# A change to a kernel

A Trainium2 kernel in Tile for eight cores. Each change is traced through the code before it is run; then its result is given, and at the end why.

## The inputs

From the reference program:

~~~python
kernel_name = 'mk_prb_d2_jaxref_r8_2454fa'
~~~

The reference program's inputs, by name, type and shape, before any split over the cores:

~~~text
L0_attn_x: bfloat16 [2, 1024, 128]
L0_attn_Wq: bfloat16 [128, 1024]
L0_attn_bq: bfloat16 [1024]
L0_attn_Wkv: bfloat16 [128, 256]
L0_attn_bkv: bfloat16 [256]
L0_attn_Wo: bfloat16 [1024, 128]
L0_ffn_router_w: bfloat16 [128, 14]
L0_ffn_w1: bfloat16 [14, 128, 256]
L0_ffn_b1: bfloat16 [14, 256]
L0_ffn_w2: bfloat16 [14, 256, 128]
L0_ffn_b2: bfloat16 [14, 128]
L1_attn_W_in: bfloat16 [128, 512]
L1_attn_W_delta: bfloat16 [256, 256]
L1_attn_b_delta: bfloat16 [256]
L1_attn_W_B: bfloat16 [256, 16]
L1_attn_W_C: bfloat16 [256, 16]
L1_attn_A_log: bfloat16 [256, 16]
L1_attn_D_param: bfloat16 [256]
L1_attn_W_out: bfloat16 [256, 128]
L1_ffn_gate_w: bfloat16 [8, 128]
L1_ffn_w1: bfloat16 [8, 512, 128]
L1_ffn_w2: bfloat16 [8, 128, 512]
~~~

## The kernel

This version passes the check below. Parts that the changes do not touch are left out, as marked.

~~~python
import math
import numpy as np
import ml_dtypes
import concourse.bass as bass
from concourse import mybir
F32 = mybir.dt.float32
BF = mybir.dt.bfloat16
ALU = mybir.AluOpType
ACTF = mybir.ActivationFunctionType
AX = mybir.AxisListType
GROUPS = [list(range(8))]
ALL = ("core_a", "core_b", "hbm")
ORDERED = {mybir.EngineType.PE, mybir.EngineType.Activation, mybir.EngineType.DVE, mybir.EngineType.Pool}
LNEXP = "natural_log_exp_and_others"
def input_shard_spec():
    return {
        "L0_attn_x": ("core_a", None, None),
        "L1_attn_W_delta": (None, ("core_b", "hbm")),
        "L1_attn_b_delta": (("core_b", "hbm"),),
        "L1_attn_A_log": (("core_b", "hbm"), None),
        "L1_attn_D_param": (("core_b", "hbm"),),
        "L1_ffn_w1": (ALL, None, None),
        "L1_ffn_w2": (ALL, None, None),
    }
# ... lines 25 to 37 left out
    mis = np.zeros((128, 248), np.float32)
# ... lines 39 to 42 left out
def kernel(tc, ins, outs):
    nc = tc.nc
    T = {k: nc.inline_tensor(v, name="tab_" + k) for k, v in _tables().items()}
    V, S, G, PE = nc.vector, nc.scalar, nc.gpsimd, nc.tensor
    sy = nc.sync
    out = outs[0]
    cbd = nc.dram_tensor("cbd", [8 * 256], BF)
    ohd = nc.dram_tensor("ohd", [14 * 256], BF)
    with tc.manual_schedule(engines=ORDERED), tc.tile_pool(name="w", bufs=1) as wp, tc.tile_pool(name="s", bufs=1) as sp, \
            tc.tile_pool(name="r", bufs=2) as rp, \
            tc.tile_pool(name="ps", bufs=5, space=bass.MemoryType.PSUM) as psp, \
            tc.tile_pool(name="pa", bufs=1, space=bass.MemoryType.PSUM) as pap:
        def ps(shape=(128, 512), dt=F32):
            return psp.tile(list(shape), dt, name="ps", tag="ps")
        j_sy = sy.partition_id() % 4
        b_pe = PE.partition_id() // 4
        j_v = V.partition_id() % 4
        j_g = G.partition_id() % 4
        def table(name):
            tc.keep_in_program_order(S.preload_act_table_set(name))
        table(LNEXP)
        def load(name, shape, src, eng=None):
            t = wp.tile(list(shape), BF, name=name)
# ... lines 66 to 68 left out
        xk = wp.tile([128, 2, 4, 128], BF, name="xk")
# ... lines 70 to 72 left out
        mis = load("mis", (128, 248), T["mis"][:, :], S)
# ... lines 74 to 76 left out
        own = wp.tile([128, 288], BF, name="own")
        sy.dma_start(out=own[:], in_=T["own"][bass.ds(j_sy, 1), :, :])
# ... lines 79 to 85 left out
        dpar = wp.tile([128, 1], BF, name="dpar")
        G.memset(dpar[:], 0.0)
        wout = wp.tile([128, 4, 128], BF, name="wout")
        wno = wp.tile([128, 2, 64], BF, name="wno")
        ident = mis[:, 0:128]
        mask = own[:, 256:288]
        eps = wp.tile([128, 1], F32, name="eps")
        V.memset(eps[:], 1e-5)
        nh = wp.tile([128, 1], F32, name="nh")
        V.memset(nh[:], -0.5)
        junk = wp.tile([128, 512], BF, name="junk")
        V.memset(junk[:], 0.0)
        warm = pap.tile([128, 512], F32, name="warm", tag="yp")
        for _ in range(9):
            PE.matmul(warm[:], lhsT=junk[:, 0:128], rhs=junk[:], start=True, stop=True)
        vv = sp.tile([128, 8, 132], BF, name="vv")
        V.memset(vv[:, :, 128:129], 1.0)
        identf = wp.tile([128, 128], F32, name="identf")
        G.tensor_copy(out=identf[:], in_=ident)
        rwf = sp.tile([128, 14], F32, name="rwf")
        G.tensor_copy(out=rwf[:], in_=rw[:])
        ohT = sp.tile([128, 256], BF, name="ohT")
        G.memset(ohT[:], 0.0)
        xo = sp.tile([128, 2, 128], BF, name="xo")
        for h in range(2):
            G.tensor_copy(out=xo[:, h, :], in_=xk[:, h, bass.ds(j_g, 1), :].rearrange("p o d -> p (o d)"))
        bkf = sp.tile([128, 1], F32, name="bkf")
        G.tensor_copy(out=bkf[:], in_=bk[:])
        bvf = sp.tile([128, 1], F32, name="bvf")
        G.tensor_copy(out=bvf[:], in_=bv[:])
        bqf = sp.tile([128, 8], F32, name="bqf")
        G.tensor_copy(out=bqf[:], in_=bq[:])
        mvk = sp.tile([128, 2, 4, 2], F32, name="mvk")
        rsk = sp.tile([128, 2, 4], F32, name="rsk")
        def ln_stats(xs, mv, nm):
            n = len(xs)
            st = sp.tile([128, n, 6], F32, name="st" + nm)
# ... lines 123 to 126 left out
        def rstd_act(h):
            S.activation(out=rsk[:, h, :], in_=mvk[:, h, :, 1], func=ACTF.Ln, bias=eps[:, 0:1])
            S.activation(out=rsk[:, h, :], in_=rsk[:, h, :], func=ACTF.Exp, scale=-0.5)
        def ln_apply(o, xin, mean, rs, eng=V):
            eng.tensor_scalar(out=o, in0=xin, scalar1=mean, scalar2=rs, op0=ALU.subtract, op1=ALU.mult)
        xnk = sp.tile([128, 2, 4, 128], BF, name="xnk")
        xnT = sp.tile([128, 1024], BF, name="xnT")
        kT = sp.tile([128, 1024], BF, name="kT")
        xno = sp.tile([128, 2, 128], F32, name="xno")
        xnoTf = sp.tile([128, 2, 128], F32, name="xnoTf")
        xnoT = sp.tile([128, 256], BF, name="xnoT")
        def ln_norm(h, eng):
            for g in range(4):
                ln_apply(xnk[:, h, g, :], xk[:, h, g, :], mvk[:, h, g, 0:1], rsk[:, h, g:g + 1], eng)
        def ln_T(h):
            tp = ps((128, 4, 128), BF)
            for g in range(4):
                PE.transpose(tp[:, g, :], xnk[:, h, g, :], ident)
            S.copy(out=xnT[:, h * 512:(h + 1) * 512].rearrange("d (p g) -> d g p", g=4), in_=tp[:])
        def k_mm(h):
            p = ps()
            sl = slice(h * 512, (h + 1) * 512)
            PE.matmul(p[:], lhsT=wkv[:, 0:128], rhs=xnT[:, sl], start=True, stop=False)
            PE.matmul(p[:], lhsT=ident, rhs=peT[:, sl], start=False, stop=True)
            S.activation(out=kT[:, sl], in_=p[:], func=ACTF.Identity, bias=bkf[:, 0:1])
        def v_mm(h):
            p = ps((128, 4, 128))
            for k in range(4):
                kb = 4 * h + k
                PE.matmul(p[:, k, :], lhsT=xnT[:, kb * 128:(kb + 1) * 128], rhs=wkv[:, 128:256], start=True, stop=True)
            S.copy(out=vv[:, 4 * h:4 * h + 4, 0:128], in_=p[:])
        qT = sp.tile([128, 8, 8, 32], BF, name="qT")
        def q_mm(hh, eng):
            p = ps((128, 2, 256))
            for k in range(2):
# ... lines 162 to 173 left out
        scale = 1.0 / math.sqrt(128)
        oT = sp.tile([128, 2, 8, 4, 32], BF, name="oT")
        zall = sp.tile([128, 4, 4], F32, name="zall")
        class Chunk:
# ... lines 178 to 190 left out
            def score(self, n=1):
                c = self.c
                for _ in range(n):
# ... lines 194 to 199 left out
                    pt = rp.tile([128, 512], BF, name="pt", tag="pt", bufs=6)
# ... lines 201 to 205 left out
            def pv(self, n=1):
                if self.oa is None:
                    self.oa = pap.tile([128, 4, 256], F32, name="oa", tag="oa")
                for _ in range(n):
                    kb, pt = self.pend.pop(0)
                    for blk in self.blocks(kb):
                        bank = blk // 2 * 2
                        self.left[bank] -= 1
                        PE.matmul(self.oa[:, blk, 0:129], lhsT=pt[:, blk * 128:(blk + 1) * 128], rhs=vv[:, kb, 0:129],
                                  start=bank not in self.seen, stop=self.left[bank] == 0)
                        self.seen.add(bank)
            def norm(self):
                rz = rp.tile([128, 4, 1], F32, name="rz", tag="rz")
                V.reciprocal(out=rz[:], in_=self.oa[:, :, 128:129])
                self.on = rp.tile([128, 4, 128], BF, name="on", tag="on")
                V.tensor_tensor(out=self.on[:], in0=self.oa[:, :, 0:128], in1=rz[:].to_broadcast([128, 4, 128]),
                                op=ALU.mult)
                V.tensor_copy(out=zall[:, self.c, :], in_=self.oa[:, :, 128])
            def flip(self):
                c = self.c
                p = ps((128, 4, 128), BF)
                for blk in range(4):
                    PE.transpose(p[:, blk, :], self.on[:, blk, :], ident)
                g0 = 2 * (c % 2)
                S.activation(out=oT[:, c // 2, :, g0:g0 + 2, :].rearrange("p h g r -> p g h r"),
                             in_=p[:].rearrange("p b (h r) -> p (b h) r", h=4).rearrange("p (g h) r -> p g h r", g=2),
                             func=ACTF.Identity, bias=bvf[:, 0:1])
        wr = sp.tile([128, 2], F32, name="wr")
        oh = sp.tile([128, 2, 14], F32, name="oh")
        ex = sp.tile([128, 2, 14], F32, name="ex")
        def route():
# ... lines 237 to 239 left out
            mx = sp.tile([128, 2, 1], F32, name="mx")
# ... lines 241 to 243 left out
        def route_w():
            sm = sp.tile([128, 2], F32, name="sm")
            for h in range(2):
                S.activation(out=ex[:, h, :], in_=ex[:, h, :], func=ACTF.Exp, accum_out=sm[:, h:h + 1])
            V.reciprocal(out=wr[:], in_=sm[:])
        def route_T():
            op = ps((14, 2, 128))
            for h in range(2):
                PE.transpose(op[:, h, :], oh[:, h, :], identf[:])
            V.tensor_copy(out=ohT[0:14, :], in_=op[:].rearrange("p a b -> p (a b)"))
            sy.dma_start(out=ohd[:].rearrange("(e t) -> e t", e=14), in_=ohT[0:14, :])
        msk = rp.tile([128, 16, 256], BF, name="msk", tag="dr")[:, 0:14, :]
        xm = rp.tile([128, 16, 256], BF, name="xm", tag="dr")
        def load_msk():
            sy.dma_start(out=msk.rearrange("p e t -> p (e t)"),
                         in_=ohd[:].rearrange("(o f) -> o f", o=1).to_broadcast([128, 14 * 256]))
        hid = []
        def masks(e):
            p = ps((128, 2, 256))
            for k in range(2):
                PE.matmul(p[:, k, :], lhsT=mis[:, e + k:e + k + 1].to_broadcast([128, 128]), rhs=ohT[:],
                          start=True, stop=True)
            V.tensor_tensor(out=xm[:, e:e + 2, :], in0=p[:], in1=xnoT[:].unsqueeze(1).to_broadcast([128, 2, 256]),
                            op=ALU.mult)
        def ffn0_in(e):
            if not hid:
                hid.append(pap.tile([128, 2, 256], F32, name="hid", tag="yp"))
            for k in range(2):
                for c in range(2):
                    PE.matmul(hid[0][:, c, :], lhsT=w10[:, e + k, c::2], rhs=xm[:, e + k, :],
                              start=(e + k + c == 0), stop=False)
            if e == 12:
                for c in range(2):
                    PE.matmul(hid[0][:, c, :], lhsT=b1[:, c::2], rhs=ohT[0:14, :], start=False, stop=c == 1)
        gm = [[sp.tile([128, 14, 128], BF, name=f"gm{c}{h}") for h in range(2)] for c in range(2)]
        gt = sp.tile([128, 2, 256], BF, name="gt")
        def ffn0_act():
            S.activation(out=gt[:], in_=hid[0][:], func=ACTF.Gelu)
        def ffn0_mask(c, h, eng):
            sl = slice(h * 128, (h + 1) * 128)
            eng.tensor_tensor(out=gm[c][h][:], in0=msk[:, :, sl],
                              in1=gt[:, c, sl].unsqueeze(1).to_broadcast([128, 14, 128]), op=ALU.mult)
        x1 = sp.tile([128, 2, 128], F32, name="x1")
        xn1Tf = sp.tile([128, 2, 128], F32, name="xn1Tf")
        xn1T = sp.tile([128, 2, 128], BF, name="xn1T")
        xall = [sp.tile([128, 8, 128], BF, name=f"xall{h}") for h in range(2)]
        xas = {}
        sms = {}
        def x1_moe(h, c):
            if c == 0:
                xas[h] = ps((128, 128))
            p = xas[h]
            for e in range(14):
                PE.matmul(p[:], lhsT=gm[c][h][:, e, :], rhs=w20[:, e, c, :], start=(e == 0 and c == 0), stop=False)
            if c == 1:
                PE.matmul(p[:], lhsT=ohT[0:14, h * 128:(h + 1) * 128], rhs=b2[:], start=False, stop=True)
        def x1_wo(h):
            pw = ps((128, 128))
            for k in range(8):
                PE.matmul(pw[:], lhsT=oT[:, h, k, :, :].rearrange("p g r -> p (g r)"), rhs=wo[:, k, :],
                          start=(k == 0), stop=(k == 7))
            xa = rp.tile([128, 128], F32, name="xa", tag="xa")
            V.tensor_tensor(out=xa[:], in0=pw[:], in1=xo[:, h, :], op=ALU.add)
            sms[h] = xa
        def x1_sum(h):
            V.scalar_tensor_tensor(out=x1[:, h, :], in0=xas[h][:], scalar=wr[:, h:h + 1], in1=sms[h][:],
                                   op0=ALU.mult, op1=ALU.add)
        def x1_norm(h):
            mv = sp.tile([128, 2], F32, name=f"mvx{h}")
            ln_stats([x1[:, h, :]], [mv[:]], f"x{h}")
            rs = sp.tile([128, 1], F32, name=f"rsx{h}")
            V.tensor_scalar(out=rs[:], in0=mv[:, 1:2], scalar1=1e-5, scalar2=None, op0=ALU.add)
            G.tensor_tensor(out=rs[:], in0=rs[:], in1=nh[:], op=ALU.pow)
            xn = rp.tile([128, 128], F32, name="xn1", tag="xn1")
            ln_apply(xn[:], x1[:, h, :], mv[:, 0:1], rs[:, 0:1])
            xas[h] = xn
        def x1_send(h):
            tp = ps((128, 128))
            PE.transpose(tp[:], xas[h][:], identf[:])
            V.tensor_copy(out=xn1T[:, h, :], in_=tp[:])
            with tc.collective(replica_groups=GROUPS, shared_outs=[xall[h][:]], sems=1) as cc:
                (recv,) = cc.sems
                cc.remote_dma_broadcast_einops(xall[h][:], xn1T[:, h, :], remote_sem=recv, repeat="R p f -> S p R f")
                cc.wait_inc(recv, 16, acquire=[xall[h][:]])
            S.copy(out=xn1Tf[:, h, :], in_=tp[:])
        wall = sp.tile([128, 8, 1024], BF, name="wall")
        def send_experts():
            wtp = ps((128, 8, 128), BF)
            for c in range(4):
                PE.transpose(wtp[:, c, :], we1[:, c, :], ident)
            for c in range(4):
                PE.transpose(wtp[:, 4 + c, :], we2[:, c::4], ident)
            wt = sp.tile([128, 1024], BF, name="wt")
            wtpf = wtp[:].rearrange("p a b -> p (a b)")
            S.copy(out=wt[:, 0:512], in_=wtpf[:, 0:512])
            S.copy(out=wt[:, 512:1024], in_=wtpf[:, 512:1024])
            with tc.collective(replica_groups=GROUPS, shared_outs=[wall[:]], sems=1, stream="w") as cc:
                (recv,) = cc.sems
                cc.remote_dma_broadcast_einops(wall[:], wt[:], remote_sem=recv, repeat="R p f -> S p R f")
                cc.wait_inc(recv, 16, acquire=[wall[:]])
        nA = sp.tile([128, 8], F32, name="nA")
        winh = sp.tile([128, 256], BF, name="winh")
        wnoh = sp.tile([128, 2, 64], BF, name="wnoh")
        wbr = sp.tile([128, 2, 8, 16], BF, name="wbr")
        wcr = sp.tile([128, 2, 8, 16], BF, name="wcr")
        dD = sp.tile([128, 64], BF, name="dD")
        sel = sp.tile([128, 64, 16], BF, name="sel")
        self_ = sel[:].rearrange("p d n -> p (d n)")
        def ssm_consts():
            S.activation(out=nA[:], in_=alog[:], func=ACTF.Exp)
            G.tensor_scalar(out=winh[:], in0=win[:], scalar1=0.5, scalar2=None, op0=ALU.mult)
            G.tensor_scalar(out=wnoh[:], in0=wno[:], scalar1=0.5, scalar2=None, op0=ALU.mult)
            G.tensor_copy(out=wbr[:], in_=wb[:].unsqueeze(2).to_broadcast([128, 2, 8, 16]))
            G.tensor_copy(out=wcr[:], in_=wc[:].unsqueeze(2).to_broadcast([128, 2, 8, 16]))
            G.tensor_tensor(out=dD[:], in0=mis[:, 0:64], in1=dpar[:, 0:1].to_broadcast([128, 64]), op=ALU.mult)
            G.tensor_scalar(out=nA[:], in0=nA[:], scalar1=-1.0, scalar2=None, op0=ALU.mult)
        G.tensor_copy(out=sel[:], in_=mis[:, 0:64].unsqueeze(2).to_broadcast([128, 64, 16]))
        dls = [sp.tile([128, 512], BF, name=f"dl{h}") for h in range(2)]
        for h in range(2):
            G.memset(dls[h][:], 0.0)
        st = {}
        def pre_u(h):
            rhs = xall[h][:].rearrange("p (b j) q -> p b q j", b=2)[:, bass.ds(b_pe, 1), :, :].rearrange(
                "p o q j -> p (o q) j")
            uT = rp.tile([128, 2, 512], BF, name="uT", tag="uT")
            uo = rp.tile([128, 512], BF, name="uo", tag="uo")
            if h == 1:
                table("silu_and_others")
            for c in range(3):
# ... lines 373 to 380 left out
                else:
                    th = rp.tile([128, 512], F32, name="th", tag="th", bufs=2)
# ... lines 383 to 386 left out
        def pre_delta(h):
            s = st[h]
            pd = ps()
            for c in range(2):
                PE.matmul(pd[0:64, :], lhsT=wdl[:, c, :], rhs=s["uT"][:, c, :], start=(c == 0), stop=(c == 1))
            e = rp.tile([64, 512], F32, name="spe", tag="spe")
            V.tensor_scalar(out=e[:], in0=pd[0:64, :], scalar1=bdl[:, 0:1], scalar2=40.0, op0=ALU.add, op1=ALU.min)
            S.activation(out=e[:], in_=e[:], func=ACTF.Exp)
            S.activation(out=e[:], in_=e[:], func=ACTF.Ln, bias=1.0)
            s["e"], s["pd"] = e, pd
        def pre_bc(h):
            s = st[h]
            bc = rp.tile([128, 2, 512], BF, name="bc", tag="bc")
            for q, w in enumerate((wbr, wcr)):
                p = ps()
                for c in range(2):
                    PE.matmul(p[:], lhsT=w[:, c, :, :].rearrange("p a b -> p (a b)"), rhs=s["uT"][:, c, :],
                              start=(c == 0), stop=(c == 1))
                S.copy(out=bc[:, q, :], in_=p[:])
            s["bc"] = bc
        def pre_du(h):
            s = st[h]
            dl = dls[h]
            V.scalar_tensor_tensor(out=dl[0:64, :], in0=s["pd"][0:64, :], scalar=bdl[:, 0:1], in1=s["e"][:], op0=ALU.add,
                                   op1=ALU.max)
            du = rp.tile([64, 512], BF, name="du", tag="du")
            V.tensor_tensor(out=du[:], in0=dl[0:64, :], in1=s["uo"][0:64, :], op=ALU.mult)
            dr = rp.tile([128, 8, 512], BF, name="dr", tag="dr")
            s.update(dl=dl, du=du, dr=dr)
            for i in range(2 if h == 0 else 0, 8):
                sy.dma_start(out=dr[:, i, :], in_=du[8 * i:8 * i + 8, :].unsqueeze(1).to_broadcast([8, 16, 512]))
        def pre_d(h):
            yp = pap.tile([128, 512], F32, name="yp", tag="yp")
            PE.matmul(yp[64:128, :], lhsT=dD[:], rhs=st[h]["uo"][:], start=True, stop=False)
            st[h]["yp"] = yp
        def tile_a(h, i):
            s = st[h]
            p = ps()
            PE.matmul(p[:], lhsT=self_[:, i * 128:(i + 1) * 128], rhs=s["dl"][:], start=True, stop=True)
            a = rp.tile([128, 512], F32, name="a", tag="a", bufs=4)
            S.activation(out=a[:], in_=p[:], func=ACTF.Exp, scale=nA[:, i:i + 1])
            if h == 0 and i < 2:
                p = ps()
                PE.matmul(p[:], lhsT=self_[0:64, i * 128:(i + 1) * 128], rhs=s["du"][:], start=True, stop=True)
                S.copy(out=s["dr"][:, i, :], in_=p[:])
            s[i] = a
        def tile_b(h, i):
            s = st[h]
            bb = rp.tile([128, 512], BF, name="bb", tag="bb", bufs=4)
            eng = V if h == 0 and i == 0 else G
            eng.tensor_tensor(out=bb[:], in0=s["dr"][:, i, :], in1=s["bc"][:, 0, :], op=ALU.mult)
            s[i] = (s[i], bb)
        def tile_scan(h, i):
            s = st[h]
            a, bb = s[i]
            hs = rp.tile([128, 512], BF, name="hs", tag="hs", bufs=9)
            V.tensor_tensor_scan(out=hs[:], data0=a[:], data1=bb[:],
                                 initial=0.0 if h == 0 else st[0]["hs"][i][:, 511:512], op0=ALU.mult, op1=ALU.add)
            s["hs"][i] = hs
            hc = rp.tile([128, 512], BF, name="hc", tag="hc", bufs=3)
            V.tensor_tensor(out=hc[:], in0=hs[:], in1=s["bc"][:, 1, :], op=ALU.mult)
            s[i] = hc
        def tile_y(h, i):
            PE.matmul(st[h]["yp"][64:128, :], lhsT=mis[:, 128 + 56 - 8 * i:128 + 120 - 8 * i], rhs=st[h][i][:],
                      start=False, stop=(i == 7))
        yT = [sp.tile([128, 4, 128], BF, name=f"yT{h}") for h in range(2)]
        yall = [sp.tile([128, 8, 512], BF, name=f"yall{h}") for h in range(2)]
        def mamba_out(h):
            s = st[h]
            V.tensor_tensor(out=yT[h][64:128, :, :].rearrange("p j q -> p q j"),
                            in0=s["yp"][64:128, :].rearrange("p (q j) -> p q j", j=4),
                            in1=s["uo"][64:128, :].rearrange("p (q j) -> p q j", j=4), op=ALU.mult)
            with tc.collective(replica_groups=GROUPS, shared_outs=[yall[h][64:128, :, :]], sems=1) as cc:
                (recv,) = cc.sems
                cc.remote_dma_broadcast_einops(yall[h][64:128, :, :], yT[h][64:128, :, :].rearrange("p j q -> p (j q)"),
                                               remote_sem=recv, repeat="R p f -> S p R f")
                cc.wait_inc(recv, 16, acquire=[yall[h][64:128, :, :]])
        cbT = sp.tile([8, 256], BF, name="cbT")
        cbr = sp.tile([128, 8, 256], BF, name="cbr")
        gwf = sp.tile([128, 8], F32, name="gwf")
        gst = {}
        def gate_w():
            gp = ps((128, 8), BF)
            PE.transpose(gp[:], gw[:], mis[0:8, 0:8])
            S.copy(out=gwf[:], in_=gp[:])
        def gate_a(h):
            lp = ps((128, 8))
            PE.matmul(lp[:], lhsT=xn1Tf[:, h, :], rhs=gwf[:], start=True, stop=True)
            lg = rp.tile([128, 8], F32, name="lg", tag="lg")
            S.copy(out=lg[:], in_=lp[:])
            gst[h] = lg
        def gate_b(h):
            lg = gst[h]
            t8 = rp.tile([128, 8], F32, name="t8", tag="t8")
            V.max(out=t8[:], in_=lg[:])
            ge = rp.tile([128, 8], F32, name="ge", tag="ge")
            V.tensor_scalar(out=ge[:], in0=lg[:], scalar1=t8[:, 1:2], scalar2=None, op0=ALU.is_ge)
            V.tensor_scalar(out=lg[:], in0=lg[:], scalar1=t8[:, 0:1], scalar2=None, op0=ALU.subtract)
            S.activation(out=lg[:], in_=lg[:], func=ACTF.Exp)
            gst[h] = (ge, lg)
        def gate_c(h):
            ge, lg = gst[h]
            V.tensor_tensor(out=ge[:], in0=ge[:], in1=lg[:], op=ALU.mult)
            sm = rp.tile([128, 1], F32, name="sm1", tag="sm1")
            V.reduce_sum(out=sm[:], in_=ge[:], axis=AX.X)
            V.reciprocal(out=sm[:], in_=sm[:])
            V.tensor_scalar(out=ge[:], in0=ge[:], scalar1=sm[:, 0:1], scalar2=None, op0=ALU.mult)
        def gate_d(h):
            op = ps((8, 128))
            PE.transpose(op[:], gst[h][0][:], identf[:])
            S.copy(out=cbT[:, h * 128:(h + 1) * 128], in_=op[:])
        xc = sp.tile([128, 8, 256], BF, name="xc")
        def moe_in():
            sy.dma_start(out=cbd[:].rearrange("(e t) -> e t", e=8), in_=cbT[:])
            sy.dma_start(out=cbr[:].rearrange("p e t -> p (e t)"),
                         in_=cbd[:].rearrange("(o f) -> o f", o=1).to_broadcast([128, 2048]))
        def moe_xc():
            V.tensor_tensor(out=xc[:], in0=cbr[:],
                            in1=xn1T[:].rearrange("p h q -> p (h q)").unsqueeze(1).to_broadcast([128, 8, 256]), op=ALU.mult)
        m1 = []
        hts = {}
        def moe_l1(e, half):
            p = ps((128, 2, 256))
            for c in range(2):
                k = half * 2 + c
                PE.matmul(p[:, c, :], lhsT=wall[:, e, k * 128:(k + 1) * 128], rhs=xc[:, e, :], start=True, stop=True)
            ht = rp.tile([128, 2, 256], BF, name="ht", tag="ht", bufs=3)
            S.activation(out=ht[:], in_=p[:], func=ACTF.Relu)
            hts[e, half] = ht
        def moe_l2(e, half):
            if not m1:
                m1.append(pap.tile([128, 2, 128], F32, name="m1", tag="oa"))
            for c in range(2):
                k = half * 2 + c
                for h in range(2):
                    PE.matmul(m1[0][:, h, :], lhsT=hts[e, half][:, c, h * 128:(h + 1) * 128],
                              rhs=wall[:, e, 512 + k * 128:512 + (k + 1) * 128],
                              start=(e == 0 and k == 0 and h == 0), stop=(e == 7 and k == 3 and h == 1))
        base = sp.tile([128, 256], BF, name="base")
        ball = sp.tile([128, 8, 256], BF, name="ball")
        def moe_out():
            V.tensor_tensor(out=base[:], in0=m1[0][:].rearrange("p a b -> p (a b)"),
                            in1=x1[:].rearrange("p a b -> p (a b)"), op=ALU.add)
            with tc.collective(replica_groups=GROUPS, shared_outs=[ball[:]], sems=1, stream="w") as cc:
                (recv,) = cc.sems
                cc.remote_dma_broadcast_einops(ball[:], base[:], remote_sem=recv, repeat="R p f -> S p R f")
                cc.wait_inc(recv, 16, acquire=[ball[:]])
        ov = out[:, :, :].rearrange("b (h q j) d -> b h q j d", h=2, j=4)
        bv4 = ball[:].rearrange("p (b j) (h d) -> p b h j d", b=2, h=2)
        def final(h, b, eng):
            p = ps((128, 4, 128))
            for j in range(4):
                for s in range(4):
                    PE.matmul(p[:, j, :], lhsT=yall[h][64:128, 4 * b + s, j * 128:(j + 1) * 128],
                              rhs=wout[64:128, s, :], start=(s == 0), stop=(s == 3 and eng is V))
                if eng is not V:
                    PE.matmul(p[:, j, :], lhsT=ident, rhs=ball[:, 4 * b + j, h * 128:(h + 1) * 128], start=False,
                              stop=True)
            ot = rp.tile([128, 4, 128], BF, name="ot", tag="ot", bufs=4)
            if eng is V:
                V.tensor_tensor(out=ot[:], in0=p[:], in1=bv4[:, b, h, :, :], op=ALU.add)
            else:
                S.copy(out=ot[:], in_=p[:])
            sy.dma_start(out=ov[b, h, :, :, :], in_=ot[:])
        def fill(n):
            w = pap.tile([128, 512], F32, name="warm", tag="yp")
            for _ in range(n):
                PE.matmul(w[:], lhsT=junk[:, 0:128], rhs=junk[:], start=True, stop=True)
        mvo = sp.tile([128, 2, 2], F32, name="mvo")
        rso = sp.tile([128, 2], F32, name="rso")
# ... lines 557 to 559 left out
        V.tensor_copy(out=mvo[:], in_=mvk[:, :, bass.ds(j_v, 1), :].rearrange("p h o s -> p h (o s)"))
        ln_norm(0, V)
        ln_T(0)
        V.tensor_copy(out=rso[:], in_=rsk[:, :, bass.ds(j_v, 1)].rearrange("p h o -> p (h o)"))
        tpos = []
        for k in range(2):
            ln_apply(xno[:, k, :], xo[:, k, :], mvo[:, k, 0:1], rso[:, k:k + 1])
            tpo = ps((128, 128))
            PE.transpose(tpo[:], xno[:, k, :], identf[:])
            tpos.append(tpo)
        for k in range(2):
            V.tensor_copy(out=xnoTf[:, k, :], in_=tpos[k][:])
            S.copy(out=xnoT[:, (1 - k) * 128:(2 - k) * 128], in_=tpos[1 - k][:])
        ln_norm(1, G)
        route()
        k_mm(0)
# ... lines 576 to 586 left out
        bdl = load("bdl", (64, 1), ins["L1_attn_b_delta"][:].rearrange("(d o) -> d o", o=1))
# ... lines 588 to 590 left out
        sy.dma_start(out=dpar[0:64, :], in_=ins["L1_attn_D_param"][:].rearrange("(d o) -> d o", o=1))
        sy.dma_start(out=wout[64:128, :, :], in_=ins["L1_attn_W_out"][:, :].rearrange("(j k) m -> k j m", j=4))
        gw = load("gw", (8, 128), ins["L1_ffn_gate_w"][:, :])
        c0, c1, c2, c3 = Chunk(0), Chunk(1), Chunk(2), Chunk(3)
# ... lines 595 to 612 left out
        ffn0_in(10)
        c1.score(1)
        c0.pv(2)
        ffn0_in(12)
        c1.score(2)
        c0.norm()
        ln_T(1)
        k_mm(1)
        route_w()
        c1.pv(2)
        c0.flip()
        table("gelu_and_others")
        ffn0_act()
        c1.pv(2)
        v_mm(1)
        c1.norm()
        ffn0_mask(0, 0, V)
        c1.flip()
        table("exp_and_others")
        ffn0_mask(1, 0, V)
        c2.score(2)
        x1_moe(0, 0)
        x1_wo(0)
        c2.score(1)
        x1_moe(0, 1)
        x1_sum(0)
        x1_norm(0)
        c2.pv(1)
        c2.score(1)
        c2.pv(1)
        c2.score(1)
        c2.pv(1)
        c2.score(1)
        x1_send(0)
        ssm_consts()
        ffn0_mask(0, 1, V)
        c3.score(1)
        c2.pv(3)
        c3.score(1)
        c2.norm()
        ffn0_mask(1, 1, V)
        c3.score(2)
        x1_moe(1, 0)
        c2.flip()
        c3.pv(1)
        for _ in range(4):
            c3.score(1)
            c3.pv(1)
        pre_u(0)
        c3.pv(3)
        pre_delta(0)
        c3.norm()
        x1_moe(1, 1)
        pre_bc(0)
        pre_du(0)
        tile_a(0, 0)
        tile_b(0, 0)
        c3.flip()
        tile_a(0, 1)
        tile_b(0, 1)
        pre_d(0)
        tile_scan(0, 0)
        tile_a(0, 2)
        tile_b(0, 2)
        x1_wo(1)
        x1_sum(1)
        x1_norm(1)
        tile_a(0, 3)
        tile_scan(0, 1)
        tile_y(0, 0)
        x1_send(1)
        tile_b(0, 3)
        tile_scan(0, 2)
        send_experts()
        tile_y(0, 1)
        gate_w()
        gate_a(0)
        tile_a(0, 4)
        tile_b(0, 4)
        gate_a(1)
        tile_scan(0, 3)
        gate_b(0)
        gate_b(1)
        tile_y(0, 2)
        tile_a(0, 5)
        tile_b(0, 5)
        tile_scan(0, 4)
        gate_c(0)
        gate_c(1)
        tile_y(0, 3)
        tile_a(0, 6)
        tile_b(0, 6)
        pre_u(1)
        gate_d(0)
        gate_d(1)
        moe_in()
        tile_scan(0, 5)
        tile_y(0, 4)
        pre_delta(1)
        tile_a(0, 7)
        tile_b(0, 7)
        tile_scan(0, 6)
        tile_y(0, 5)
        pre_bc(1)
        pre_du(1)
        moe_xc()
        tile_a(1, 0)
        tile_b(1, 0)
        tile_scan(0, 7)
        tile_y(0, 6)
        tile_a(1, 1)
        tile_b(1, 1)
        mh = [(e, k) for e in range(8) for k in range(2)]
        l2 = []
        def moe_step(n):
            for _ in range(n):
                if mh:
                    moe_l1(*mh[0])
                    l2.append(mh.pop(0))
                if len(l2) > 1 or (l2 and not mh):
                    moe_l2(*l2.pop(0))
        moe_step(2)
        tile_a(1, 2)
        tile_b(1, 2)
        tile_scan(1, 0)
        tile_y(0, 7)
        mamba_out(0)
        pre_d(1)
        for i in range(1, 8):
            moe_step(2)
            if i + 2 < 8:
                tile_a(1, i + 2)
                tile_b(1, i + 2)
            tile_scan(1, i)
            moe_step(1)
            tile_y(1, i - 1)
            if i == 6:
                moe_out()
        tile_y(1, 7)
        mamba_out(1)
        final(0, 0, S)
        final(0, 1, S)
        final(1, 0, V)
        final(1, 1, S)
~~~

## The check

Each version is built for the chip and then run in the instruction-level simulator with its race detector on. The run must end, and the outputs must be finite and agree with the reference within bounds. A version can fail by a data race, a semaphore race, a deadlock, NaN or inf, wrong values, a read of memory that it has not written, or a refusal by the build. The simulator fills memory that was never written with NaN and refuses most reads of bytes that still belong to an earlier tile. Tile gives a tile its slot at its first write; tiles of one tag take their slots in the order in which the code first writes them, while other ready work may be reordered; a deadlock over slots is found when the kernel is built.

## Change 1, to the kernel above

~~~diff
--- before.py
+++ after.py
@@ -46,7 +46,7 @@
     V, S, G, PE = nc.vector, nc.scalar, nc.gpsimd, nc.tensor
     sy = nc.sync
     out = outs[0]
-    cbd = nc.dram_tensor("cbd", [8 * 256], BF)
+    cbd = [nc.dram_tensor(f"cbd{h}", [8 * 128], BF) for h in range(2)]
     ohd = nc.dram_tensor("ohd", [14 * 256], BF)
     with tc.manual_schedule(engines=ORDERED), tc.tile_pool(name="w", bufs=1) as wp, tc.tile_pool(name="s", bufs=1) as sp, \
             tc.tile_pool(name="r", bufs=2) as rp, \
@@ -56,8 +56,6 @@
             return psp.tile(list(shape), dt, name="ps", tag="ps")
         j_sy = sy.partition_id() % 4
         b_pe = PE.partition_id() // 4
-        j_v = V.partition_id() % 4
-        j_g = G.partition_id() % 4
         def table(name):
             tc.keep_in_program_order(S.preload_act_table_set(name))
         table(LNEXP)
@@ -96,8 +94,10 @@
         junk = wp.tile([128, 512], BF, name="junk")
         V.memset(junk[:], 0.0)
         warm = pap.tile([128, 512], F32, name="warm", tag="yp")
-        for _ in range(9):
+        for _ in range(8):
             PE.matmul(warm[:], lhsT=junk[:, 0:128], rhs=junk[:], start=True, stop=True)
+        j_v = V.partition_id() % 4
+        b_v = V.partition_id() // 4
         vv = sp.tile([128, 8, 132], BF, name="vv")
         V.memset(vv[:, :, 128:129], 1.0)
         identf = wp.tile([128, 128], F32, name="identf")
@@ -107,8 +107,6 @@
         ohT = sp.tile([128, 256], BF, name="ohT")
         G.memset(ohT[:], 0.0)
         xo = sp.tile([128, 2, 128], BF, name="xo")
-        for h in range(2):
-            G.tensor_copy(out=xo[:, h, :], in_=xk[:, h, bass.ds(j_g, 1), :].rearrange("p o d -> p (o d)"))
         bkf = sp.tile([128, 1], F32, name="bkf")
         G.tensor_copy(out=bkf[:], in_=bk[:])
         bvf = sp.tile([128, 1], F32, name="bvf")
@@ -252,10 +250,10 @@
                 PE.transpose(op[:, h, :], oh[:, h, :], identf[:])
             V.tensor_copy(out=ohT[0:14, :], in_=op[:].rearrange("p a b -> p (a b)"))
             sy.dma_start(out=ohd[:].rearrange("(e t) -> e t", e=14), in_=ohT[0:14, :])
-        msk = rp.tile([128, 16, 256], BF, name="msk", tag="dr")[:, 0:14, :]
-        xm = rp.tile([128, 16, 256], BF, name="xm", tag="dr")
+        msk = sp.tile([128, 14, 256], BF, name="msk")
+        xm = sp.tile([128, 14, 256], BF, name="xm")
         def load_msk():
-            sy.dma_start(out=msk.rearrange("p e t -> p (e t)"),
+            sy.dma_start(out=msk[:].rearrange("p e t -> p (e t)"),
                          in_=ohd[:].rearrange("(o f) -> o f", o=1).to_broadcast([128, 14 * 256]))
         hid = []
         def masks(e):
@@ -347,7 +345,7 @@
         wbr = sp.tile([128, 2, 8, 16], BF, name="wbr")
         wcr = sp.tile([128, 2, 8, 16], BF, name="wcr")
         dD = sp.tile([128, 64], BF, name="dD")
-        sel = sp.tile([128, 64, 16], BF, name="sel")
+        sel = sp.tile([64, 64, 16], BF, name="sel")
         self_ = sel[:].rearrange("p d n -> p (d n)")
         def ssm_consts():
             S.activation(out=nA[:], in_=alog[:], func=ACTF.Exp)
@@ -357,10 +355,7 @@
             G.tensor_copy(out=wcr[:], in_=wc[:].unsqueeze(2).to_broadcast([128, 2, 8, 16]))
             G.tensor_tensor(out=dD[:], in0=mis[:, 0:64], in1=dpar[:, 0:1].to_broadcast([128, 64]), op=ALU.mult)
             G.tensor_scalar(out=nA[:], in0=nA[:], scalar1=-1.0, scalar2=None, op0=ALU.mult)
-        G.tensor_copy(out=sel[:], in_=mis[:, 0:64].unsqueeze(2).to_broadcast([128, 64, 16]))
-        dls = [sp.tile([128, 512], BF, name=f"dl{h}") for h in range(2)]
-        for h in range(2):
-            G.memset(dls[h][:], 0.0)
+        G.tensor_copy(out=sel[:], in_=mis[0:64, 0:64].unsqueeze(2).to_broadcast([64, 64, 16]))
         st = {}
         def pre_u(h):
             rhs = xall[h][:].rearrange("p (b j) q -> p b q j", b=2)[:, bass.ds(b_pe, 1), :, :].rearrange(
@@ -406,35 +401,43 @@
             s["bc"] = bc
         def pre_du(h):
             s = st[h]
-            dl = dls[h]
-            V.scalar_tensor_tensor(out=dl[0:64, :], in0=s["pd"][0:64, :], scalar=bdl[:, 0:1], in1=s["e"][:], op0=ALU.add,
+            dd = rp.tile([64, 2, 512], BF, name="dd", tag="dd")
+            V.scalar_tensor_tensor(out=dd[:, 0, :], in0=s["pd"][0:64, :], scalar=bdl[:, 0:1], in1=s["e"][:], op0=ALU.add,
                                    op1=ALU.max)
-            du = rp.tile([64, 512], BF, name="du", tag="du")
-            V.tensor_tensor(out=du[:], in0=dl[0:64, :], in1=s["uo"][0:64, :], op=ALU.mult)
-            dr = rp.tile([128, 8, 512], BF, name="dr", tag="dr")
-            s.update(dl=dl, du=du, dr=dr)
-            for i in range(2 if h == 0 else 0, 8):
-                sy.dma_start(out=dr[:, i, :], in_=du[8 * i:8 * i + 8, :].unsqueeze(1).to_broadcast([8, 16, 512]))
+            V.tensor_tensor(out=dd[:, 1, :], in0=dd[:, 0, :], in1=s["uo"][0:64, :], op=ALU.mult)
+            s.update(dd=dd, dr={})
+        def spread(h, i):
+            s = st[h]
+            dr = rp.tile([128, 2, 512], BF, name="dr", tag="drt", bufs=6)
+            s["dr"][i] = dr
+            if h == 0 and i < 2:
+                for k in range(2):
+                    p = ps()
+                    PE.matmul(p[:], lhsT=self_[:, i * 128:(i + 1) * 128], rhs=s["dd"][:, k, :], start=True, stop=True)
+                    if k == 0:
+                        a = rp.tile([128, 512], F32, name="a", tag="a", bufs=4)
+                        S.activation(out=a[:], in_=p[:], func=ACTF.Exp, scale=nA[:, i:i + 1])
+                        s[i] = a
+                    else:
+                        S.copy(out=dr[:, k, :], in_=p[:])
+            else:
+                sy.dma_start(out=dr[:], in_=s["dd"][8 * i:8 * i + 8, :, :].rearrange("d k t -> d (k t)").unsqueeze(
+                    1).to_broadcast([8, 16, 1024]))
         def pre_d(h):
             yp = pap.tile([128, 512], F32, name="yp", tag="yp")
             PE.matmul(yp[64:128, :], lhsT=dD[:], rhs=st[h]["uo"][:], start=True, stop=False)
             st[h]["yp"] = yp
         def tile_a(h, i):
             s = st[h]
-            p = ps()
-            PE.matmul(p[:], lhsT=self_[:, i * 128:(i + 1) * 128], rhs=s["dl"][:], start=True, stop=True)
-            a = rp.tile([128, 512], F32, name="a", tag="a", bufs=4)
-            S.activation(out=a[:], in_=p[:], func=ACTF.Exp, scale=nA[:, i:i + 1])
-            if h == 0 and i < 2:
-                p = ps()
-                PE.matmul(p[:], lhsT=self_[0:64, i * 128:(i + 1) * 128], rhs=s["du"][:], start=True, stop=True)
-                S.copy(out=s["dr"][:, i, :], in_=p[:])
-            s[i] = a
+            if i not in s:
+                a = rp.tile([128, 512], F32, name="a", tag="a", bufs=4)
+                S.activation(out=a[:], in_=s["dr"][i][:, 0, :], func=ACTF.Exp, scale=nA[:, i:i + 1])
+                s[i] = a
         def tile_b(h, i):
             s = st[h]
             bb = rp.tile([128, 512], BF, name="bb", tag="bb", bufs=4)
             eng = V if h == 0 and i == 0 else G
-            eng.tensor_tensor(out=bb[:], in0=s["dr"][:, i, :], in1=s["bc"][:, 0, :], op=ALU.mult)
+            eng.tensor_tensor(out=bb[:], in0=s["dr"][i][:, 1, :], in1=s["bc"][:, 0, :], op=ALU.mult)
             s[i] = (s[i], bb)
         def tile_scan(h, i):
             s = st[h]
@@ -449,20 +452,23 @@
         def tile_y(h, i):
             PE.matmul(st[h]["yp"][64:128, :], lhsT=mis[:, 128 + 56 - 8 * i:128 + 120 - 8 * i], rhs=st[h][i][:],
                       start=False, stop=(i == 7))
-        yT = [sp.tile([128, 4, 128], BF, name=f"yT{h}") for h in range(2)]
-        yall = [sp.tile([128, 8, 512], BF, name=f"yall{h}") for h in range(2)]
+        ys = [sp.tile([128, 8, 128], BF, name=f"ys{h}") for h in range(2)]
+        yr = [sp.tile([128, 8, 128], BF, name=f"yr{h}") for h in range(2)]
+        for h in range(2):
+            G.memset(ys[h][64:128, :, :], 0.0)
         def mamba_out(h):
             s = st[h]
-            V.tensor_tensor(out=yT[h][64:128, :, :].rearrange("p j q -> p q j"),
+            V.tensor_tensor(out=ys[h][64:128, :, :].rearrange("p (b j) q -> p b q j", b=2)[:, bass.ds(b_v, 1), :, :].rearrange(
+                "p o q j -> p (o q) j"),
                             in0=s["yp"][64:128, :].rearrange("p (q j) -> p q j", j=4),
                             in1=s["uo"][64:128, :].rearrange("p (q j) -> p q j", j=4), op=ALU.mult)
-            with tc.collective(replica_groups=GROUPS, shared_outs=[yall[h][64:128, :, :]], sems=1) as cc:
+            with tc.collective(replica_groups=GROUPS, shared_outs=[yr[h][64:128, :, :]], sems=1) as cc:
                 (recv,) = cc.sems
-                cc.remote_dma_broadcast_einops(yall[h][64:128, :, :], yT[h][64:128, :, :].rearrange("p j q -> p (j q)"),
-                                               remote_sem=recv, repeat="R p f -> S p R f")
-                cc.wait_inc(recv, 16, acquire=[yall[h][64:128, :, :]])
-        cbT = sp.tile([8, 256], BF, name="cbT")
-        cbr = sp.tile([128, 8, 256], BF, name="cbr")
+                inc = cc.remote_dma_broadcast_einops(yr[h][64:128, :, :], ys[h][64:128, :, :], remote_sem=recv,
+                                                     rearrange="R P S F -> S P R F")
+                cc.wait_inc(recv, inc, acquire=[yr[h][64:128, :, :]])
+        cbT = [sp.tile([8, 128], BF, name=f"cbT{h}") for h in range(2)]
+        cbr = [sp.tile([128, 8, 128], BF, name=f"cbr{h}") for h in range(2)]
         gwf = sp.tile([128, 8], F32, name="gwf")
         gst = {}
         def gate_w():
@@ -494,60 +500,47 @@
         def gate_d(h):
             op = ps((8, 128))
             PE.transpose(op[:], gst[h][0][:], identf[:])
-            S.copy(out=cbT[:, h * 128:(h + 1) * 128], in_=op[:])
-        xc = sp.tile([128, 8, 256], BF, name="xc")
-        def moe_in():
-            sy.dma_start(out=cbd[:].rearrange("(e t) -> e t", e=8), in_=cbT[:])
-            sy.dma_start(out=cbr[:].rearrange("p e t -> p (e t)"),
-                         in_=cbd[:].rearrange("(o f) -> o f", o=1).to_broadcast([128, 2048]))
-        def moe_xc():
-            V.tensor_tensor(out=xc[:], in0=cbr[:],
-                            in1=xn1T[:].rearrange("p h q -> p (h q)").unsqueeze(1).to_broadcast([128, 8, 256]), op=ALU.mult)
-        m1 = []
+            S.copy(out=cbT[h][:], in_=op[:])
+        xc = [sp.tile([128, 8, 128], BF, name=f"xc{h}") for h in range(2)]
+        def moe_in(h):
+            sy.dma_start(out=cbd[h][:].rearrange("(e t) -> e t", e=8), in_=cbT[h][:])
+            sy.dma_start(out=cbr[h][:].rearrange("p e t -> p (e t)"),
+                         in_=cbd[h][:].rearrange("(o f) -> o f", o=1).to_broadcast([128, 1024]))
+        def moe_xc(h):
+            V.tensor_tensor(out=xc[h][:], in0=cbr[h][:], in1=xn1T[:, h, :].unsqueeze(1).to_broadcast([128, 8, 128]),
+                            op=ALU.mult)
+        m1 = {}
         hts = {}
-        def moe_l1(e, half):
-            p = ps((128, 2, 256))
-            for c in range(2):
-                k = half * 2 + c
-                PE.matmul(p[:, c, :], lhsT=wall[:, e, k * 128:(k + 1) * 128], rhs=xc[:, e, :], start=True, stop=True)
-            ht = rp.tile([128, 2, 256], BF, name="ht", tag="ht", bufs=3)
+        def moe_l1(h, e):
+            p = ps((128, 4, 128))
+            for c in range(4):
+                PE.matmul(p[:, c, :], lhsT=wall[:, e, c * 128:(c + 1) * 128], rhs=xc[h][:, e, :], start=True, stop=True)
+            ht = rp.tile([128, 4, 128], BF, name="ht", tag="ht", bufs=3)
             S.activation(out=ht[:], in_=p[:], func=ACTF.Relu)
-            hts[e, half] = ht
-        def moe_l2(e, half):
+            hts[h, e] = ht
+        def moe_l2(h, e):
             if not m1:
-                m1.append(pap.tile([128, 2, 128], F32, name="m1", tag="oa"))
-            for c in range(2):
-                k = half * 2 + c
-                for h in range(2):
-                    PE.matmul(m1[0][:, h, :], lhsT=hts[e, half][:, c, h * 128:(h + 1) * 128],
-                              rhs=wall[:, e, 512 + k * 128:512 + (k + 1) * 128],
-                              start=(e == 0 and k == 0 and h == 0), stop=(e == 7 and k == 3 and h == 1))
-        base = sp.tile([128, 256], BF, name="base")
-        ball = sp.tile([128, 8, 256], BF, name="ball")
-        def moe_out():
-            V.tensor_tensor(out=base[:], in0=m1[0][:].rearrange("p a b -> p (a b)"),
-                            in1=x1[:].rearrange("p a b -> p (a b)"), op=ALU.add)
-            with tc.collective(replica_groups=GROUPS, shared_outs=[ball[:]], sems=1, stream="w") as cc:
+                m1[0] = pap.tile([128, 2, 512], F32, name="m1", tag="oa")
+            for c in range(4):
+                PE.matmul(m1[0][:, h, 0:128], lhsT=hts[h, e][:, c, :], rhs=wall[:, e, 512 + c * 128:512 + (c + 1) * 128],
+                          start=(e == 0 and c == 0), stop=(e == 7 and c == 3))
+        base = sp.tile([128, 2, 128], F32, name="base")
+        on = sp.tile([128, 2, 128], BF, name="own_out")
+        oall = [sp.tile([128, 8, 128], BF, name=f"oall{h}") for h in range(2)]
+        def moe_out(h):
+            V.tensor_tensor(out=base[:, h, :], in0=m1[0][:, h, 0:128], in1=x1[:, h, :], op=ALU.add)
+        ov = out[:, :, :].rearrange("b (h q j) d -> h q b j d", h=2, j=4)
+        def final(h):
+            p = ps((128, 128))
+            for r in range(8):
+                PE.matmul(p[:], lhsT=yr[h][64:128, r, :], rhs=wout[64:128, r % 4, :], start=(r == 0), stop=(r == 7))
+            V.tensor_tensor(out=on[:, h, :], in0=p[:], in1=base[:, h, :], op=ALU.add)
+            with tc.collective(replica_groups=GROUPS, shared_outs=[oall[h][:]], sems=1, stream="w") as cc:
                 (recv,) = cc.sems
-                cc.remote_dma_broadcast_einops(ball[:], base[:], remote_sem=recv, repeat="R p f -> S p R f")
-                cc.wait_inc(recv, 16, acquire=[ball[:]])
-        ov = out[:, :, :].rearrange("b (h q j) d -> b h q j d", h=2, j=4)
-        bv4 = ball[:].rearrange("p (b j) (h d) -> p b h j d", b=2, h=2)
-        def final(h, b, eng):
-            p = ps((128, 4, 128))
-            for j in range(4):
-                for s in range(4):
-                    PE.matmul(p[:, j, :], lhsT=yall[h][64:128, 4 * b + s, j * 128:(j + 1) * 128],
-                              rhs=wout[64:128, s, :], start=(s == 0), stop=(s == 3 and eng is V))
-                if eng is not V:
-                    PE.matmul(p[:, j, :], lhsT=ident, rhs=ball[:, 4 * b + j, h * 128:(h + 1) * 128], start=False,
-                              stop=True)
-            ot = rp.tile([128, 4, 128], BF, name="ot", tag="ot", bufs=4)
-            if eng is V:
-                V.tensor_tensor(out=ot[:], in0=p[:], in1=bv4[:, b, h, :, :], op=ALU.add)
-            else:
-                S.copy(out=ot[:], in_=p[:])
-            sy.dma_start(out=ov[b, h, :, :, :], in_=ot[:])
+                cc.remote_dma_broadcast_einops(oall[h][:], on[:, h, :], remote_sem=recv, repeat="R p f -> S p R f")
+                cc.wait_inc(recv, 16, acquire=[oall[h][:]])
+            for b in range(2):
+                sy.dma_start(out=ov[h, :, b, :, :], in_=oall[h][:, 4 * b:4 * b + 4, :])
         def fill(n):
             w = pap.tile([128, 512], F32, name="warm", tag="yp")
             for _ in range(n):
@@ -563,15 +556,18 @@
         V.tensor_copy(out=rso[:], in_=rsk[:, :, bass.ds(j_v, 1)].rearrange("p h o -> p (h o)"))
         tpos = []
         for k in range(2):
-            ln_apply(xno[:, k, :], xo[:, k, :], mvo[:, k, 0:1], rso[:, k:k + 1])
+            ln_apply(xno[:, k, :], xk[:, k, bass.ds(j_v, 1), :].rearrange("p o d -> p (o d)"), mvo[:, k, 0:1],
+                     rso[:, k:k + 1])
             tpo = ps((128, 128))
             PE.transpose(tpo[:], xno[:, k, :], identf[:])
             tpos.append(tpo)
         for k in range(2):
             V.tensor_copy(out=xnoTf[:, k, :], in_=tpos[k][:])
-            S.copy(out=xnoT[:, (1 - k) * 128:(2 - k) * 128], in_=tpos[1 - k][:])
+        for k in range(2):
+            S.copy(out=xnoT[:, k * 128:(k + 1) * 128], in_=tpos[k][:])
         ln_norm(1, G)
         route()
+        V.tensor_copy(out=xo[:], in_=xk[:, :, bass.ds(j_v, 1), :].rearrange("p h o d -> p h (o d)"))
         k_mm(0)
         q_mm(0, S)
         route_T()
@@ -612,145 +608,158 @@
         masks(12)
         ffn0_in(10)
         c1.score(1)
-        c0.pv(2)
         ffn0_in(12)
         c1.score(2)
+        c0.pv(2)
         c0.norm()
-        ln_T(1)
-        k_mm(1)
-        route_w()
-        c1.pv(2)
-        c0.flip()
         table("gelu_and_others")
         ffn0_act()
-        c1.pv(2)
-        v_mm(1)
+        c1.pv(4)
+        c0.flip()
         c1.norm()
         ffn0_mask(0, 0, V)
+        ln_T(1)
         c1.flip()
+        ffn0_mask(1, 0, V)
+        k_mm(1)
         table("exp_and_others")
-        ffn0_mask(1, 0, V)
+        route_w()
+        x1_wo(0)
+        x1_moe(0, 0)
         c2.score(2)
-        x1_moe(0, 0)
-        x1_wo(0)
-        c2.score(1)
         x1_moe(0, 1)
         x1_sum(0)
         x1_norm(0)
-        c2.pv(1)
-        c2.score(1)
+        v_mm(1)
+        c2.score(2)
         c2.pv(1)
         c2.score(1)
         c2.pv(1)
         c2.score(1)
         x1_send(0)
+        ffn0_mask(0, 1, V)
+        c2.pv(4)
         ssm_consts()
-        ffn0_mask(0, 1, V)
-        c3.score(1)
-        c2.pv(3)
-        c3.score(1)
+        send_experts()
         c2.norm()
+        gate_w()
+        gate_a(0)
         ffn0_mask(1, 1, V)
         c3.score(2)
+        c2.flip()
+        gate_b(0)
         x1_moe(1, 0)
-        c2.flip()
+        c3.score(1)
         c3.pv(1)
-        for _ in range(4):
-            c3.score(1)
-            c3.pv(1)
+        gate_c(0)
+        c3.score(1)
         pre_u(0)
-        c3.pv(3)
+        gate_d(0)
+        moe_in(0)
+        c3.pv(1)
         pre_delta(0)
+        c3.score(2)
+        c3.pv(2)
+        pre_bc(0)
+        c3.score(2)
+        c3.pv(2)
+        pre_du(0)
+        for i in range(6):
+            spread(0, i)
+        tile_b(0, 0)
+        tile_b(0, 1)
+        c3.pv(2)
         c3.norm()
+        tile_scan(0, 0)
         x1_moe(1, 1)
-        pre_bc(0)
-        pre_du(0)
-        tile_a(0, 0)
-        tile_b(0, 0)
+        pre_d(0)
         c3.flip()
-        tile_a(0, 1)
-        tile_b(0, 1)
-        pre_d(0)
-        tile_scan(0, 0)
         tile_a(0, 2)
         tile_b(0, 2)
+        tile_scan(0, 1)
         x1_wo(1)
         x1_sum(1)
+        tile_y(0, 0)
+        tile_a(0, 3)
+        tile_b(0, 3)
         x1_norm(1)
-        tile_a(0, 3)
-        tile_scan(0, 1)
-        tile_y(0, 0)
+        tile_scan(0, 2)
+        tile_y(0, 1)
         x1_send(1)
-        tile_b(0, 3)
-        tile_scan(0, 2)
-        send_experts()
-        tile_y(0, 1)
-        gate_w()
-        gate_a(0)
+        moe_xc(0)
+        moe_l1(0, 0)
         tile_a(0, 4)
         tile_b(0, 4)
+        spread(0, 6)
+        spread(0, 7)
         gate_a(1)
         tile_scan(0, 3)
-        gate_b(0)
         gate_b(1)
         tile_y(0, 2)
+        moe_l1(0, 1)
+        moe_l2(0, 0)
         tile_a(0, 5)
         tile_b(0, 5)
         tile_scan(0, 4)
-        gate_c(0)
         gate_c(1)
         tile_y(0, 3)
+        moe_l1(0, 2)
+        moe_l2(0, 1)
         tile_a(0, 6)
         tile_b(0, 6)
+        gate_d(1)
+        moe_in(1)
         pre_u(1)
-        gate_d(0)
-        gate_d(1)
-        moe_in()
         tile_scan(0, 5)
         tile_y(0, 4)
+        moe_l2(0, 2)
         pre_delta(1)
         tile_a(0, 7)
         tile_b(0, 7)
         tile_scan(0, 6)
-        tile_y(0, 5)
         pre_bc(1)
         pre_du(1)
-        moe_xc()
+        for i in range(6):
+            spread(1, i)
+        tile_y(0, 5)
+        moe_l1(0, 3)
+        tile_scan(0, 7)
+        tile_y(0, 6)
+        moe_xc(1)
         tile_a(1, 0)
         tile_b(1, 0)
-        tile_scan(0, 7)
-        tile_y(0, 6)
+        moe_l1(0, 4)
+        moe_l2(0, 3)
         tile_a(1, 1)
         tile_b(1, 1)
-        mh = [(e, k) for e in range(8) for k in range(2)]
-        l2 = []
-        def moe_step(n):
-            for _ in range(n):
-                if mh:
-                    moe_l1(*mh[0])
-                    l2.append(mh.pop(0))
-                if len(l2) > 1 or (l2 and not mh):
-                    moe_l2(*l2.pop(0))
-        moe_step(2)
-        tile_a(1, 2)
-        tile_b(1, 2)
         tile_scan(1, 0)
         tile_y(0, 7)
         mamba_out(0)
         pre_d(1)
+        steps = [(0, 5), (0, 6), (0, 7)] + [(1, e) for e in range(8)]
+        l2 = [(0, 4)]
+        def moe_step():
+            if steps:
+                moe_l1(*steps[0])
+                l2.append(steps.pop(0))
+            if len(l2) > 1 or (l2 and not steps):
+                moe_l2(*l2.pop(0))
         for i in range(1, 8):
-            moe_step(2)
-            if i + 2 < 8:
-                tile_a(1, i + 2)
-                tile_b(1, i + 2)
+            if i == 1:
+                spread(1, 6)
+                spread(1, 7)
+            tile_a(1, i + 1) if i < 7 else None
+            tile_b(1, i + 1) if i < 7 else None
+            moe_step()
             tile_scan(1, i)
-            moe_step(1)
             tile_y(1, i - 1)
-            if i == 6:
-                moe_out()
+            moe_step()
+            if i == 5:
+                moe_out(0)
+                final(0)
+        while l2:
+            moe_step()
+        moe_out(1)
         tile_y(1, 7)
         mamba_out(1)
-        final(0, 0, S)
-        final(0, 1, S)
-        final(1, 0, V)
-        final(1, 1, S)
+        final(1)
~~~

### Trace

1. The diff, in order.
 - `cbd` becomes two DRAM tensors of 8*128; `j_g` goes, `j_v` moves down, `b_v` is added; warm-up matmuls 9 to 8.
 - The G copies into `xo` go; V writes `xo` after `route()`, and `xno` reads `xk` directly.
 - `msk`, `xm` leave tag "dr" for pool `sp`.
 - `sel` and its copy drop to 64 partitions; `dls` and its memsets go; `dd` replaces `dl` and `du`.
 - `spread` with tag "drt" (6 slots) takes over the dr DMAs and the first two `a` tiles; `tile_a`, `tile_b` read `s["dr"][i]`.
 - `ys`, `yr` replace `yT`, `yall`; `mamba_out` sends with `rearrange`.
 - `cbT`, `cbr`, `xc` split by h; the MoE runs per (h, e); `m1` spans two banks.
 - `final(h)` sums on the owner, then broadcasts `on` to `oall`; `ball` and `ot` go.
 - The `xnoT` copies and the main schedule are reordered.

2. `cbd` and `cbT`. `cbd[h]` holds 1024 elements; `"(e t) -> e t", e=8` gives [8, 128], the shape of `cbT[h]`. The broadcast read is [128, 1024], as is `cbr[h]` flattened. The write precedes the read on the same tensor in `moe_in(h)`, and the read's consumer is `moe_xc(h)`. `gate_d(0)` precedes `moe_in(0)`, and `gate_d(1)` precedes `moe_in(1)`. Names and sizes agree.

3. Does anything read `xo` or `j_v` too early? `ln_apply(xno...)` now names `xk[:, k, bass.ds(j_v, 1), :]`, the values that the copies held. The printed reader of `xo` is `x1_wo`, far after the V copy. `j_v` is defined before its first printed use. `load`, `route` and others are partly left out, so a hidden use of `j_g` cannot be checked. `xnoT` gets `tpos[0]` in columns 0:128 and `tpos[1]` in 128:256, as before.

4. Space: -16384 for old "dr", +14336 for `msk` and `xm`, +12288 for "drt", +2048 for `dd` over `du`, -2048 for `dls`, +2048 for `ys` over `yT`, -12288 for `yr` over `yall`, +1024 for `base` and `on`, -4096 for `ot`; `oall` equals `ball`. The net is about -3 KiB per partition. In PSUM, "oa" was 4*256*4 = 4096 bytes and `m1` is 2*512*4 = 4096; with 5 banks of "ps" and 1 of "yp" the sum stays 8.

5. Is the 64-partition `sel` enough? `self_[:, i*128:(i+1)*128]` has 64 rows, as has `s["dd"][:, k, :]`, so the contraction is 64. Column d*16+n of block i selects row 8i+d. The DMA takes rows 8i to 8i+7, each repeated 16 times, to partition d*16+n: the same map. Both sides have 128*1024 elements: [128, 2, 512] against [8, 16, 1024]. The old zero rows served only the 128-row product.

6. Can an unwritten half of `dr` be read? For (0,0) and (0,1), `spread` writes only half 1 and puts `a` in `s[i]`. `tile_a(0,0)` and `tile_a(0,1)` are never called, and `if i not in s` would skip them. Other tiles get both halves by DMA. No NaN enters there.

7. "drt" slots. `spread(0,0..5)` takes six. `spread(0,6)` and `(0,7)` come after `tile_b(0,0)`, `tile_b(0,1)` and later ones. `spread(1,0..5)` follows `tile_a(0,7)` and `tile_b(0,7)`, so every h=0 tile has its last reader earlier in the code. `spread(1,6)`, `(1,7)` at i=1 follow `tile_b(1,0)` and `tile_b(1,1)`. No cycle. Tag "a": two from `spread`, then `tile_scan(0,0)` precedes `tile_a(0,2)`; at most about three of four are live. "hc": `tile_y(0,5)` precedes `tile_scan(0,7)`, so three suffice. "hs": the ninth slot serves `tile_scan(1,0)`, which then frees `hs(0,0)`.

8. Does delaying `c0.pv(2)` overflow "pt", with 6 slots? `c1` is consumed by 4 `pv` and `c0` by 2, so at most 6 are pending if none was popped earlier: exactly six. `c2`: scores 2+2, pv 1, score 1, pv 1, score 1, pv 4; peak 4, six each. `c3`: 3, pv 1, 1, pv 1, 2, pv 2, 2, pv 2, pv 2; peak 4, eight each. `score` is partly left out, but these counts fit.

9. Reads moved earlier. `c2.score(2)` follows `k_mm(1)`; the first `c2.pv` follows `v_mm(1)`. `x1_moe(0,0)` follows `ffn0_mask(0,0)`, and `x1_moe(0,1)` follows `ffn0_mask(1,0)`. `route_w` precedes `x1_sum(0)`. `x1_wo(0)` follows the flips of c0 and c1, and `x1_wo(1)` follows c3's. `ssm_consts` precedes `spread(0,0)`. Each writer comes first.

10. "ps" has 5 slots. `xas[1]` lives from `x1_moe(1,0)` to `x1_sum(1)`, and `pd` from `pre_delta(0)` to `pre_du(0)`. Three remain for scores and the two short `pre_bc` tiles, each evacuated near its production. "yp": `hid` is read by `ffn0_act` before `pre_d(0)`; `pre_d(0)` precedes `tile_y(0,0)`; `mamba_out(0)` precedes `pre_d(1)`.

11. `m1`. The first `moe_l2(0,0)` follows `c3.norm`, which reads the last `oa`. h=0 and h=1 occupy separate 2 KiB banks, each with a start at e=0, c=0. By the Trainium skill's PSUM page, a start clears the written bits of its own bank only, so the second group cannot harm the first. `moe_out(0)` reads bank 0 while PE works in bank 1.

12. MoE steps. Before the loop, l1 ran (0,0) to (0,4) and l2 (0,0) to (0,3), so `l2 = [(0, 4)]` is right. Trip i=1: l1(0,5), l2(0,4); l1(0,6), l2(0,5). Trip 2: l1(0,7), l2(0,6); l1(1,0), l2(0,7). So h=0 is complete before `moe_out(0)` at i=5. Call 11, in trip 6, issues l1(1,7) and l2(1,6); call 12 issues l2(1,7). The `while` is empty and `moe_out(1)` is complete. At most two `ht` tiles are pending of 3.

13. The exchange. Rank r = 4b+s puts its y for token group j into slot 4b+j; `G.memset` zeroes the rest on partitions 64:128. "R P S F -> S P R F" delivers slot S of rank R to rank S at position R. Rank 4b+j thus receives four shards of its own batch and four zero blocks. `wout[64:128, r % 4, :]` picks shard s; zero blocks add nothing. All 8 slots of `yr` are filled before the wait ends, and only partitions 64:128 are read. The wait uses the returned `inc`; the printed code does not show how it is formed.

14. Does `final(0)` in the loop deadlock? PE waits for `yr[0]`, which needs each rank's `mamba_out(0)`, placed before it on every engine. V's add follows PE, and the send follows V. Nothing waited for is issued later. Its stream "w" carries `send_experts`, `final(0)`, `final(1)` in the same order on all ranks.

15. Output. `on` = product + m1 + x1 for the rank's own (q, d); `oall[h][:, 4b:4b+4, :]` is [q, j, d], matching `ov[h, :, b, :, :]`. Both batches and halves are covered.

16. No fault stands. The riskiest new access is the read of `yr[h][64:128, r, :]` for all r, closed by the memset of every unsent slot and `cc.wait_inc(recv, inc, acquire=[yr[h][64:128, :, :]])`; the residual doubt is that call's return value and the hidden lines. The forecast is a pass.

Verdict before the run: it passes the check (chance of passing: 81 in 100).

### Result

The version passed the check.

## Why change 1 passed

A near version read memory that it had not written, or went out of bounds:

~~~text
concourse.bass_interp.WorkerFailure: Worker process crashed during simulation: 1 (exit code 1), 2 (exit code 1), 3 (exit code 1), 4 (exit code 1), 5 (exit code 1), 6 (exit code 1), 8 (exit code 1)
Worker 1 raised RuntimeError: Attempt to read data for sbuf tensor winh_209 (id: 61) accessed memory that's uninitialized
(The other workers' errors are in this exception's `raised`, and on stderr.)
~~~

From that version to this one:

~~~diff
--- before.py
+++ after.py
@@ -640,4 +640,5 @@
         ffn0_mask(0, 1, V)
         c2.pv(4)
+        ssm_consts()
         send_experts()
         c2.norm()
@@ -658,5 +659,4 @@
         c3.pv(1)
         pre_delta(0)
-        ssm_consts()
         c3.score(2)
         c3.pv(2)
~~~

One place that a near version shows to be breakable is the new spot of `ssm_consts()`. The change moves the schedule around it and pulls `pre_u(0)` forward. `ssm_consts` holds the one printed write of `winh`: `G.tensor_scalar(out=winh[:], in0=win[:], scalar1=0.5, ...)`. The helper also writes `nA`, `wnoh`, `wbr`, `wcr` and `dD`. In the passing version it is called after `c2.pv(4)` and before `send_experts()`, so before `pre_u(0)`, `pre_delta(0)`, `pre_bc(0)` and `spread(0, 0)`.

The near version differs only in calling it after `pre_delta(0)`. Its message is "sbuf tensor winh_209 ... accessed memory that's uninitialized". Only calls between the two spots changed sides, so the reader lies among them. The message does not name the instruction. Of these calls only `c3.score`, `c3.pv` and `pre_u(0)` run code that is partly left out, and `score` and `pv` also run ahead of the helper in the passing version, so the reader is in `pre_u(0)`.

The message fits the way Tile works: Tile tracks dependencies in the order the code is traced, so a read written ahead of its only writer gets no wait for that write, and the simulator refuses the unwritten bytes. In the near order `pre_bc(0)` and `spread(0, 0)` still followed the helper, which fits `winh` being the tensor named. What a chip would read there is not run.

The trace in hindsight. The forecast was right. Step 9 came nearest the real risk, but tested only "`ssm_consts` precedes `spread(0,0)`", which covers `nA` and holds in the near version as well; it did not test `pre_u(0)` against `winh`, so its "Each writer comes first" was true but not earned. Step 16 put the risk at `yr`, where the near run says nothing, and its "every unsent slot" is wrong: all eight slots of `ys` are sent, and the memset matters for the four that V leaves unwritten. The space sum of -3072 bytes, the eight PSUM banks, the `pt` peak of six and the twelve `moe_step` calls that issue work, of the fourteen made in the loop, recount correctly. Steps 3 and 8 rested partly on left-out lines. The result settles, for the simulator, the doubt of step 13 over the returned `inc` and that of step 3 over a hidden use of `j_g`.

To carry over. When a schedule is reordered around a helper that prepares several constants, list every tile it writes and check the helper's call against the first reader of each one, here `winh` before `pre_u(0)`, not only against the reader of one tile such as `nA`.
